# A change to a kernel

A Trainium2 kernel in Tile for eight cores. Each change is traced through the code before it is run; then its result is given, and at the end why.

## The inputs

From the reference program:

~~~python
kernel_name = 'mk_seq_preln_d1_jaxref_r2_cea20f'
~~~

The reference program's inputs, by name, type and shape, before any split over the cores:

~~~text
L0_attn_x: bfloat16 [4, 2048, 512]
L0_attn_ocr_context: bfloat16 [4, 1024, 512]
L0_attn_Wq: bfloat16 [512, 512]
L0_attn_bq: bfloat16 [512]
L0_attn_Wk: bfloat16 [512, 512]
L0_attn_bk: bfloat16 [512]
L0_attn_Wv: bfloat16 [512, 512]
L0_attn_bv: bfloat16 [512]
L0_attn_Wo: bfloat16 [512, 512]
L0_attn_bo: bfloat16 [512]
L0_attn_ocr_bias: bfloat16 [512]
L0_ffn_weight: bfloat16 [512, 512]
L0_ffn_bias: bfloat16 [512]
~~~

## The kernel

This version passes the check below.

~~~python
import math
from collections import deque
from contextlib import ExitStack
import ml_dtypes
import numpy as np
import concourse.bass as bass
from concourse import mybir
BF = mybir.dt.bfloat16
F32 = mybir.dt.float32
I32 = mybir.dt.int32
AF = mybir.ActivationFunctionType
ALU = mybir.AluOpType
AX = mybir.AxisListType
PSUM = bass.MemoryType.PSUM
D = 512
SCALE = 1.0 / math.sqrt(32.0)
BAND = 0.1
EPS = 1e-5
SAFE = 1e20
def input_shard_spec():
    return {}
def _band_table():
    m = np.ones((128, 132), np.float32)
    for k in range(128):
        m[k, k:k + 5] = math.exp(BAND)
    return m.astype(ml_dtypes.bfloat16)
def _shift_table():
    m = np.zeros((128, 132), np.float32)
    for q in range(128):
        m[q, q:q + 5] = BAND / SCALE
    return m
def _edge_table():
    t = np.ones((8, 128, 4), np.float32)
    e = math.exp(BAND)
    for r in range(8):
        if r % 2 == 0:
            t[r, 0, 0] = t[r, 0, 1] = t[r, 1, 1] = e
        else:
            t[r, 126, 2] = t[r, 127, 2] = t[r, 127, 3] = e
    return t.reshape(1024, 4).astype(ml_dtypes.bfloat16)
def kernel(tc, ins, outs):
    nc = tc.nc
    out = outs[0][:].flatten_outer_dims()
    xf = ins["L0_attn_x"][:].flatten_outer_dims()
    pid = nc.partition_id()
    other = (pid // 2) * 2048 + (1 - pid % 2) * 1024
    ident_d = nc.inline_tensor(np.eye(128, dtype=ml_dtypes.bfloat16), name="ident_c")
    band_d = nc.inline_tensor(_band_table(), name="band_c")
    edge_d = nc.inline_tensor(_edge_table(), name="edge_c")
    shift_d = nc.inline_tensor(_shift_table(), name="shift_c")
    ENG = mybir.EngineType
    outer = ExitStack()
    cp = outer.enter_context(tc.tile_pool(name="const", bufs=1))
    big = outer.enter_context(tc.tile_pool(name="big", bufs=1))
    with ExitStack() as st:
        wk = st.enter_context(tc.tile_pool(name="work", bufs=2))
        ep = st.enter_context(tc.tile_pool(name="exp", bufs=5))
        gp = st.enter_context(tc.tile_pool(name="gather", bufs=2))
        sps = st.enter_context(tc.tile_pool(name="sps", bufs=3, space=PSUM))
        ops = st.enter_context(tc.tile_pool(name="ops", bufs=1, space=PSUM))
        mps = st.enter_context(tc.tile_pool(name="mps", bufs=1, space=PSUM))
        xt = {}
        def load_x(t, eng):
            x_t = big.tile([128, 2, D], BF, name=f"x{t}")
            off = pid * 1024 + t * 128 if t < 8 else other + (t - 8) * 128
            eng.dma_start(out=x_t[:], in_=xf[bass.ds(off, 256), :].rearrange("(j p) f -> p j f", p=128))
            xt[t], xt[t + 1] = x_t[:, 0, :], x_t[:, 1, :]
        wrow = {}
        def load_w(nm, a, eng):
            w = wk.tile([128, D], BF, name="wraw", bufs=4)
            src = ins["L0_ffn_weight" if nm == "f" else f"L0_attn_W{nm}"]
            eng.dma_start(out=w[:], in_=src[a * 128:(a + 1) * 128, :])
            wrow[nm, a] = w
        def col(nm, key):
            b = cp.tile([128, 4], BF, name=nm)
            nc.sync.dma_start(out=b[:], in_=ins[key][:].rearrange("(g p) -> p g", p=128))
            return b
        def rowb(nm, key):
            b = cp.tile([128, D], BF, name=nm)
            nc.sync.dma_start(out=b[:], in_=ins[key][:].partition_broadcast(128))
            return b
        WT = {nm: big.tile([128, 4, D], BF, name=f"WT{nm}") for nm in "kqvof"}
        hT = big.tile([128, 4, 2048], BF, name="hT")
        KT = big.tile([128, 4, 2048], BF, name="KT")
        QT = big.tile([128, 4, 1024], BF, name="QT")
        V = big.tile([128, 16, D], BF, name="V")
        OT = big.tile([128, 4, 1024], BF, name="OT")
        acc_all = big.tile([128, 4, 2, 256], F32, name="acc")
        acc = [acc_all[:, c] for c in range(4)]
        ident = cp.tile([128, 128], BF, name="ident")
        band = cp.tile([128, 132], BF, name="band")
        edge = cp.tile([128, 4], BF, name="edge")
        load_x(0, nc.sync)
        nc.scalar.dma_start(out=ident[:], in_=ident_d[:, :])
        for nm in "kqv":
            load_w(nm, 0, nc.scalar)
        load_x(2, nc.sync)
        bk = col("bk", "L0_attn_bk")
        bq = col("bq", "L0_attn_bq")
        ob = col("ob", "L0_attn_ocr_bias")
        load_x(4, nc.sync)
        bv = rowb("bv", "L0_attn_bv")
        nc.sync.dma_start(out=band[:], in_=band_d[:, :])
        nc.sync.dma_start(out=edge[:], in_=edge_d[bass.ds(pid * 128, 128), :])
        for t in range(6, 16, 2):
            load_x(t, nc.sync)
        bo = rowb("bo", "L0_attn_bo")
        fb = rowb("fb", "L0_ffn_bias")
        for nm in "qkvo":
            lo = 0 if nm == "o" else 128
            for i in range(4):
                nc.sync.dma_start_transpose(out=WT[nm][:, i, lo:], in_=ins[f"L0_attn_W{nm}"][lo:, i * 128:(i + 1) * 128])
        for a in range(4):
            load_w("f", a, nc.sync)
        zero = cp.tile([128, D], BF, name="zero")
        nc.vector.memset(zero[:], 0.0)
        ones = cp.tile([128, 32], BF, name="ones")
        nc.vector.memset(ones[:], 1.0)
        spread = cp.tile([128, 256], F32, name="spread")
        nc.vector.memset(spread[:], 0.0)
        gflag = cp.tile([128, 2], F32, name="gflag")
        mhalf = cp.tile([128, 2], F32, name="mhalf")
        nc.vector.memset(mhalf[:], -0.5)
        bqf = cp.tile([128, 4], F32, name="bqf")
        bkf = cp.tile([128, 4], F32, name="bkf")
        def misc(shape, dt, pro=False):
            if pro:
                return sps.tile(shape, dt, name="pm", tag="S")
            return mps.tile(shape, dt, name="mm", tag="m")
        def copy(dst, src, eng):
            (nc.scalar.copy if eng == "a" else nc.vector.tensor_copy)(dst, src)
        def transpose4(src, dst, eng="v", pro=False):
            ps = misc([128, 4, 128], BF, pro)
            for i in range(4):
                nc.tensor.transpose(ps[:, i, :], src[:, i * 128:(i + 1) * 128], ident[:])
            copy(dst, ps[:], eng)
        def wt_block(nm, a, eng="v", src=None, pro=False):
            transpose4(wrow[nm, a] if src is None else src, WT[nm][:, :, a * 128:(a + 1) * 128], eng, pro)
        def stats(srcs, tag):
            n = len(srcs)
            mv = wk.tile([128, n, 2], F32, name="mv" + tag, bufs=3)
            for j, src in enumerate(srcs):
                s6 = wk.tile([128, 6], F32, name="s6" + tag, bufs=3)
                nc.vector.bn_stats(s6[:], src)
                nc.vector.bn_aggr(mv[:, j, :], s6[:])
            rs = wk.tile([128, n], F32, name="rs" + tag, bufs=3)
            nc.gpsimd.tensor_scalar(rs[:], mv[:, :, 1], EPS, None, op0=ALU.add)
            nc.gpsimd.tensor_tensor(rs[:], rs[:], mhalf[:, :n], op=ALU.pow)
            return mv, rs
        hs = {}
        lnst = {}
        def lns(p):
            lnst[p] = stats([xt[2 * p], xt[2 * p + 1]], "a")
        def lns1(p):
            lns(p)
        def lnh(p):
            mv, rs = lnst.pop(p)
            h = wk.tile([128, 2, D], BF, name="h", bufs=3)
            for j in range(2):
                nc.vector.tensor_scalar(h[:, j, :], xt[2 * p + j], mv[:, j, 0:1], rs[:, j:j + 1], op0=ALU.subtract, op1=ALU.mult)
            hs[p] = h
        def lnT(p, eng="v"):
            h = hs.pop(p)
            ps = misc([128, 4, 256], BF, p < 4)
            for j in range(2):
                for i in range(4):
                    nc.tensor.transpose(ps[:, i, j * 128:(j + 1) * 128], h[:, j, i * 128:(i + 1) * 128], ident[:])
            copy(hT[:, :, p * 256:(p + 1) * 256], ps[:], eng)
        cur = {}
        def mm4(ps, lhsT, rhs, start, stop):
            for j in range(4):
                nc.tensor.matmul(ps[32 * j:32 * j + 32], lhsT[:, 32 * j:32 * j + 32], rhs, start=start, stop=stop,
                                 skip_group_check=True)
        def mm_T(ps, nm, g, lo, n, rng=range(4)):
            for i in rng:
                mm4(ps, WT[nm][:, i, g * 128:(g + 1) * 128], hT[:, i, lo:lo + n], i == 0, i == 3)
        def evac_T(ps, nm, g, lo, n, eng="v"):
            dst, bias = (QT, bqf) if nm == "q" else (KT, bkf)
            if eng == "a":
                nc.scalar.activation(dst[:, g, lo:lo + n], ps, AF.Identity, bias=bias[:, g:g + 1])
            else:
                nc.vector.tensor_scalar(dst[:, g, lo:lo + n], ps, bias[:, g:g + 1], None, op0=ALU.add)
        def mm_V(ps, g, tiles):
            for j, t in enumerate(tiles):
                for i in range(4):
                    mm4(ps[:, j, :], hT[:, i, t * 128:(t + 1) * 128], WT["v"][:, i, g * 128:(g + 1) * 128], i == 0, i == 3)
        def evac_V(ps, g, t0, n):
            nc.vector.tensor_tensor(V[:, t0:t0 + n, g * 128:(g + 1) * 128], ps,
                                    bv[:, g * 128:(g + 1) * 128].unsqueeze(1).to_broadcast([128, n, 128]), op=ALU.add)
        def proj_T(nm, g, lo, n, part):
            if part == 0:
                cur[nm] = misc([128, 512], F32)
            mm_T(cur[nm][:], nm, g, lo, n, (0, 1) if part == 0 else (2, 3))
            if part:
                evac_T(cur[nm][:], nm, g, lo, n)
        def proj_V(g, t0, n, part):
            if part == 0:
                cur["v"] = misc([128, 4, 128], F32)
            mm_V(cur["v"][:, 2 * part:2 * part + 2], g, range(t0 + 2 * part, t0 + 2 * part + 2))
            if part:
                evac_V(cur["v"][:], g, t0, n)
        def kq(p, ea="v", eb="v", pro=False):
            ps = misc([128, 2, 256], F32)
            ps2 = misc([128, 256], F32, True)[:] if pro else ps[:, 1, :]
            mm_T(ps[:, 0, :], "k", 0, p * 256, 256)
            mm_T(ps2, "q", 0, p * 256, 256)
            evac_T(ps[:, 0, :], "k", 0, p * 256, 256, ea)
            evac_T(ps2, "q", 0, p * 256, 256, eb)
        def v01(_):
            ps = misc([128, 4, 128], F32)
            mm_V(ps, 0, range(4))
            evac_V(ps[:], 0, 0, 4)
        def vp(p):
            ps = misc([128, 2, 128], F32)
            mm_V(ps, 0, [2 * p, 2 * p + 1])
            evac_V(ps[:], 0, 2 * p, 2)
        def kp_(p):
            ps = misc([128, 256], F32)
            mm_T(ps[:], "k", 0, p * 256, 256)
            evac_T(ps[:], "k", 0, p * 256, 256)
        units = []
        done = {}
        def visit(g, q0, qn, kts, mode=""):
            nk = 512 // qn
            for i in range(0, len(kts), nk):
                units.append((g, q0, qn, kts[i:i + nk], i == 0, i + nk >= len(kts), mode))
        def kpairs(a, b):
            return list(range(2 * a, 2 * b))
        visit(0, 0, 256, kpairs(0, 2), "A")
        visit(0, 256, 256, kpairs(0, 3), "A")
        visit(0, 512, 256, kpairs(0, 4), "A")
        visit(0, 768, 256, kpairs(0, 4), "A")
        visit(0, 0, 256, kpairs(2, 8), "B")
        visit(0, 256, 256, kpairs(3, 8), "B")
        visit(0, 512, 256, kpairs(4, 8), "B")
        visit(0, 768, 256, kpairs(4, 8), "B")
        ALL = list(range(16))
        for c, g in [(0, 1), (1, 1), (2, 1), (0, 2), (1, 2), (0, 3), (1, 3), (2, 2), (2, 3)]:
            visit(g, c * 256, 256, ALL)
            if g == 3:
                done[len(units) - 1] = [2 * c, 2 * c + 1]
        for t in (6, 7):
            for g in (1, 2, 3):
                visit(g, t * 128, 128, ALL)
            done[len(units) - 1] = [t]
        NU = len(units)
        Es, Ss = {}, {}
        def qk(u):
            g, q0, qn, kts = units[u][:4]
            for hp in range(2):
                S = sps.tile([128, 2, len(kts), qn], F32, name="S", tag="S")
                Ss[u, hp] = S
            for k, kt in enumerate(kts):
                for hh in range(4):
                    nc.tensor.matmul(Ss[u, hh // 2][:, hh % 2, k, :], KT[32 * hh:32 * hh + 32, g, kt * 128:(kt + 1) * 128],
                                     QT[32 * hh:32 * hh + 32, g, q0:q0 + qn], start=True, stop=True)
        def exps(u):
            E = ep.tile([128, 4, len(units[u][3]), units[u][2]], BF, name="E", tag="E")
            Es[u] = E
            for hp in range(2):
                nc.scalar.activation(E[:, hp * 2:hp * 2 + 2], Ss.pop((u, hp))[:], AF.Exp, scale=SCALE)
        def bands(u):
            g, q0, qn, kts = units[u][:4]
            E = Es[u]
            for k, kt in enumerate(kts):
                lo, hi = max(kt * 128 - 2, q0), min(kt * 128 + 130, q0 + qn)
                todo = []
                if kt < 8 and lo < hi:
                    o = lo - (kt * 128 - 2)
                    todo.append((lo - q0, hi - q0, band[:, o:o + hi - lo]))
                if kt == 8 and q0 + qn == 1024:
                    todo.append((qn - 2, qn, edge[:, 0:2]))
                if kt == 15 and q0 == 0:
                    todo.append((0, 2, edge[:, 2:4]))
                for a, b, m in todo:
                    sl = E[:, :, k, a:b]
                    nc.vector.tensor_tensor(sl, sl, m.unsqueeze(1).to_broadcast([128, 4, b - a]), op=ALU.mult)
                    debt[0] += 0.06 + (b - a) * 0.0022
        def pv(u):
            g, q0, qn, kts, first, last, mode = units[u]
            E = Es.pop(u)
            if first:
                cur["o"] = ops.tile([128, 2, 256], F32, name="O")
            O = cur["o"]
            for k, kt in enumerate(kts):
                end = last and k == len(kts) - 1
                for hh in range(4):
                    nc.tensor.matmul(O[32 * hh:32 * hh + 32, 0, 0:qn], V[:, kt, g * 128 + hh * 32:g * 128 + hh * 32 + 32],
                                     E[:, hh, k, :], start=(first and k == 0), stop=end, skip_group_check=True)
                for hh in range(4):
                    nc.tensor.matmul(O[32 * hh:32 * hh + 32, 1, 0:qn], ones[:], E[:, hh, k, :],
                                     start=False, stop=end, skip_group_check=True)
        debt = [0.0]
        dq = deque()
        def fin(u, tail=False):
            g, q0, qn, kts, first, last, mode = units[u]
            if not last:
                return
            O = cur["o"]
            debt[0] += 0.65
            if mode == "A":
                nc.vector.tensor_copy(acc[q0 // 256], O[:])
                return
            if mode == "B":
                od = acc[q0 // 256]
                nc.vector.tensor_tensor(od, od, O[:], op=ALU.add)
            else:
                od = wk.tile([128, 2, 256], F32, name="od")
                nc.vector.tensor_copy(od[:, :, :qn], O[:, :, :qn])
            rc = wk.tile([128, 256], F32, name="rc")
            for q in range(0, qn, 128):
                dq.append(lambda q=q: nc.vector.reciprocal(rc[:, q:q + 128], od[:, 1, q:q + 128]))
            def scale():
                eng = nc.vector if tail else nc.gpsimd
                eng.tensor_tensor(OT[:, g, q0:q0 + qn], od[:, 0, :qn], rc[:, :qn], op=ALU.mult)
                nc.gpsimd.tensor_tensor(spread[:, :qn], spread[:, :qn], od[:, 1, :qn], op=ALU.add)
                nc.gpsimd.tensor_tensor(spread[:, :qn], spread[:, :qn], rc[:, :qn], op=ALU.add)
            dq.append(scale)
        def quant(src, dst, tag, eng=None):
            peng = eng or nc.gpsimd
            s3 = src.rearrange("p (b k) -> p b k", k=32)
            am = wk.tile([128, 16], F32, name="am" + tag)
            sc = wk.tile([128, 16], F32, name="sc" + tag)
            y = wk.tile([128, 16, 32], F32, name="y" + tag)
            m = wk.tile([128, 16, 32], F32, name="m" + tag)
            inv = wk.tile([128, 16], F32, name="inv" + tag)
            nc.vector.tensor_reduce(am[:], s3, axis=AX.X, op=ALU.max, apply_absolute_value=True)
            nc.vector.tensor_scalar(sc[:], am[:], 1.0 / 7.5, 1e-30, op0=ALU.mult, op1=ALU.max)
            nc.vector.reciprocal(inv[:], sc[:])
            peng.tensor_tensor(y[:], s3, inv[:].unsqueeze(2).to_broadcast([128, 16, 32]), op=ALU.mult)
            yield
            nc.vector.tensor_scalar(m[:].bitcast(I32), y[:].bitcast(I32), 0x7F800000, None, op0=ALU.bitwise_and)
            nc.vector.tensor_scalar(m[:], m[:], 1.0, 1.5 * 2.0 ** 20, op0=ALU.max, op1=ALU.mult)
            yield
            nc.vector.tensor_tensor(y[:], y[:], m[:], op=ALU.add)
            nc.vector.tensor_tensor(y[:], y[:], m[:], op=ALU.subtract)
            peng.tensor_tensor(dst.rearrange("p (b k) -> p b k", k=32), y[:],
                               sc[:].unsqueeze(2).to_broadcast([128, 16, 32]), op=ALU.mult)
            yield
        ov = out.rearrange("(r t p) f -> p r t f", r=8, p=128)
        flags = {}
        def send(t, mine):
            every = gp.tile([128, 8, D], BF, name="every")
            with tc.collective(replica_groups=[list(range(8))], shared_outs=[every[:]], sems=1) as cc:
                (recv,) = cc.sems
                inc = cc.remote_dma_broadcast_einops(every[:], mine[:], remote_sem=recv, repeat="R p f -> S p R f")
                cc.wait_inc(recv, inc, acquire=[every[:]])
            nc.sync.dma_start(out=ov[:, :, t, :], in_=every[:])
        def ffn(t, pro=False):
            s = {}
            def xb():
                s["xb"] = wk.tile([128, D], F32, name="xb")
                nc.gpsimd.tensor_tensor(s["xb"][:], xt[t], bo[:], op=ALU.add)
            def wo(lo, hi):
                if lo == 0:
                    s["A"] = misc([128, 512], F32, pro)
                for g in range(lo, hi):
                    mm4(s["A"], OT[:, g, t * 128:(t + 1) * 128], WT["o"][:, g, :], g == 0, g == 3)
            def x1():
                s["x1"] = wk.tile([128, D], F32, name="x1")
                nc.vector.tensor_tensor(s["x1"][:], s["A"][:], s["xb"][:], op=ALU.add)
                s["mv"], s["rs"] = stats([s["x1"][:]], "f")
            def a0():
                xb()
                wo(0, 2)
            def a1():
                wo(2, 4)
                x1()
            def d0():
                s["h2"] = wk.tile([128, D], F32, name="h2")
                nc.vector.tensor_scalar(s["h2"][:], s["x1"][:], s["mv"][:, 0, 0:1], s["rs"][:, 0:1], op0=ALU.subtract, op1=ALU.mult)
                s["xd"] = wk.tile([128, D], BF, name="xd")
                s["q"] = quant(s["h2"][:], s["xd"][:], "f", nc.vector if pro else None)
                next(s["q"])
                s["x1b"] = wk.tile([128, D], F32, name="x1b")
                nc.gpsimd.tensor_tensor(s["x1b"][:], s["x1"][:], fb[:], op=ALU.add)
            def tr():
                s["xdT"] = wk.tile([128, 4, 128], BF, name="xdT")
                transpose4(s["xd"], s["xdT"][:], "v", pro)
            def f0():
                s["F"] = misc([128, 512], F32, pro)
                for i in range(2):
                    mm4(s["F"], s["xdT"][:, i, :], WT["f"][:, i, :], i == 0, False)
            def f1():
                for i in range(2, 4):
                    mm4(s["F"], s["xdT"][:, i, :], WT["f"][:, i, :], False, i == 3)
                mine = gp.tile([128, D], BF, name="mine")
                nc.vector.tensor_tensor(mine[:], s["F"][:], s["x1b"][:], op=ALU.add)
                send(t, mine)
            def f_tail():
                F = [misc([128, 256], F32, True) for _ in range(2)]
                mine = gp.tile([128, 2, 258], BF, name="mine2", bufs=1)
                nc.vector.tensor_copy(mine[:, 0, 256:258], gflag[:])
                for j in range(2):
                    for i in range(4):
                        mm4(F[j], s["xdT"][:, i, :], WT["f"][:, i, j * 256:(j + 1) * 256], i == 0, i == 3)
                    nc.vector.tensor_tensor(mine[:, j, 0:256], F[j][:], s["x1b"][:, j * 256:(j + 1) * 256], op=ALU.add)
                room = hT[:].rearrange("p a b -> p (a b)")
                every = [room[:, 4096 * j:4096 * j + 8 * w].rearrange("p (r f) -> p r f", r=8) for j, w in enumerate((258, 256))]
                with tc.collective(replica_groups=[list(range(8))], shared_outs=every, sems=2) as cc:
                    incs = [cc.remote_dma_broadcast_einops(every[j], mine[:, j, 0:258 - 2 * j], remote_sem=cc.sems[j],
                                                           repeat="R p f -> S p R f") for j in range(2)]
                    for j in range(2):
                        cc.wait_inc(cc.sems[j], incs[j], acquire=[every[j]])
                flags["every"] = every[0]
                for j in range(2):
                    nc.sync.dma_start(out=ov[:, :, t, j * 256:(j + 1) * 256], in_=every[j][:, :, 0:256])
            nq = lambda: next(s["q"])
            if pro:
                def head():
                    wo(3, 4)
                    x1()
                    top = wk.tile([128, 1], F32, name="top")
                    nc.vector.tensor_reduce(top[:], spread[:], axis=AX.X, op=ALU.max)
                    nc.vector.tensor_scalar(gflag[:], top[:].to_broadcast([128, 2]), SAFE, -1.0, op0=ALU.is_le, op1=ALU.mult)
                    nc.vector.tensor_scalar(gflag[:], gflag[:], 1.0, None, op0=ALU.add)
                def rest():
                    d0()
                    nq()
                    nq()
                    tr()
                    f_tail()
                return xb, lambda: wo(0, 3), head, rest
            return deque([("A", a0, 0, 0), ("B", a1, 1.3, 0.9), ("d", d0, 1.45, 1.2), ("d", nq, 0.75, 0.1), ("d", nq, 1.3, 1.2),
                          ("P", tr, 0.35, 0.3), ("A", f0, 0, 0), ("B", f1, 0.65, 0)])
        def wf_block(a):
            s = {}
            def q0():
                s["wd"] = wk.tile([128, D], BF, name="wd", bufs=4)
                s["q"] = quant(wrow["f", a][:], s["wd"][:], "f", nc.vector)
                next(s["q"])
            nq = lambda: next(s["q"])
            return [("d", q0, 1.6, 0.1), ("d", nq, 0.75, 0.1), ("d", nq, 1.9, 0.1)], ("P", lambda: wt_block("f", a, src=s["wd"]), 0.35, 0)
        first_use = {}
        for u, (g, q0, qn, kts, *_r) in enumerate(units):
            first_use.setdefault((g, "c", q0 // 512), u)
            for kt in kts:
                first_use.setdefault((g, "k", kt // 4), u)
        def proj_pieces(g):
            out_ = []
            def add(dl, fn, *args):
                out_.append((dl, ("A", lambda: fn(*args, 0), 0, 0)))
                out_.append((dl, ("B", lambda: fn(*args, 1), 0.65, 0)))
            for b in range(2):
                add(min(first_use[g, "c", b] - 2, first_use[g, "k", 3] + 1), proj_T, "q", g, b * 512, 512)
            for b in range(4):
                add(first_use[g, "k", b] - 2, proj_T, "k", g, b * 512, 512)
                add(first_use[g, "k", b], proj_V, g, b * 4, 4)
            return out_
        early = {
            0: [(v01, 0), (lnT, 2), (lns1, 3)], 1: [(kq, 2), (lnh, 3)], 2: [(vp, 2), (lnT, 3), (lns1, 4)], 3: [(kq, 3), (lnh, 4)],
            4: [(vp, 3), (lns1, 5)], 5: [(lnT, 4), (lnh, 5)], 6: [(kp_, 4), (lns1, 6)], 7: [(vp, 4)], 8: [(lnT, 5), (lnh, 6)],
            9: [(kp_, 5), (lns1, 7)], 10: [(vp, 5)], 11: [(lnT, 6), (lnh, 7)], 12: [(kp_, 6)], 13: [(vp, 6)], 14: [(lnT, 7)],
            15: [(kp_, 7)], 16: [(vp, 7)],
        }
        T_MAIN = 17
        LIMIT = 1.2
        HEAT = 20
        with tc.manual_schedule(engines={ENG.PE, ENG.Activation, ENG.DVE, ENG.Pool}):
            warm = misc([128, 512], F32)
            def heat(n):
                for _ in range(n):
                    nc.tensor.matmul(warm[:], zero[:, :128], zero[:], start=True, stop=True, skip_group_check=True)
            pre = wk.tile([128, 1], F32, name="pre")
            nc.scalar.activation(pre[:], mhalf[:, 0:1], AF.Exp)
            heat(10)
            lns(0)
            lns(1)
            wt_block("k", 0, "a", pro=True)
            wt_block("q", 0, "a", pro=True)
            nc.gpsimd.tensor_copy(bkf[:], bk[:])
            nc.gpsimd.tensor_tensor(bqf[:], bq[:], ob[:], op=ALU.add)
            heat(6)
            lnh(0)
            lnT(0)
            heat(3)
            lnh(1)
            wt_block("v", 0, "a", pro=True)
            lns(2)
            kq(0, "a", "v", True)
            lnT(1)
            qk(0)
            exps(0)
            kq(1)
            lnh(2)
            mp = sorted((p for g in (1, 2, 3) for p in proj_pieces(g)), key=lambda p: p[0])
            due = deque(p[0] for p in mp)
            main = deque(p[1] for p in mp)
            wfq = deque()
            for a in range(4):
                d_, p_ = wf_block(a)
                wfq.extend(d_)
                main.append(p_)
            lists = [main, wfq]
            tail_xb, tail_wo, tail_head, tail_rest = ffn(7, True)
            lock = None
            keep = []
            ready = {}
            def step(u, kinds):
                nonlocal lock
                pe = 0
                for L in list(lists):
                    if not L:
                        lists.remove(L)
                        continue
                    if L is wfq and u < 24:
                        continue
                    kind, fn, cost, lat = L[0]
                    if (kind == "d") != (kinds == "d") or any(L is x for x in stepped) or u < ready.get(id(L), 0):
                        continue
                    if kind == "d":
                        if debt[0] >= LIMIT:
                            continue
                    elif pe or (lock is not None and lock is not L):
                        continue
                    else:
                        pe = 1
                        lock = L if kind == "A" else None
                    debt[0] += cost
                    if cost and L is not main:
                        ready[id(L)] = u + max(1, math.ceil((debt[0] + lat) / 1.81))
                    L.popleft()
                    stepped.append(L)
                    fn()
            start_at = {}
            for u in range(NU):
                stepped = []
                debt[0] = max(0.0, debt[0] - 1.81)
                if u:
                    exps(u)
                if u + 1 < NU:
                    qk(u + 1)
                if u > 1:
                    pv(u - 2)
                    fin(u - 2)
                    if u - 2 in done:
                        start_at[u + 1 + units[u - 2][2] // 128] = done[u - 2]
                if u > 0:
                    bands(u - 1)
                if dq:
                    dq.popleft()()
                    debt[0] += 0.87
                if u in start_at:
                    keep.extend(ffn(t) for t in start_at[u])
                    lists.extend(keep[-len(start_at[u]):])
                for fn, p in early.get(u, ()):
                    fn(p)
                if u == 120:
                    tail_xb()
                if u >= T_MAIN:
                    step(u, "d")
                    step(u, "p")
                    while len(due) > len(main):
                        due.popleft()
                    while due and due[0] <= u and len(due) <= len(main):
                        due.popleft()
                        kind, fn = main.popleft()[:2]
                        fn()
                        lock = main if kind == "A" else None
            bands(NU - 1)
            pv(NU - 2)
            fin(NU - 2)
            tail_wo()
            pv(NU - 1)
            fin(NU - 1, True)
            while dq:
                dq.popleft()()
            tail_head()
            u = NU
            while lists:
                u += 9
                debt[0] = 0
                stepped = []
                step(u, "d")
                step(u, "p")
            warm = misc([128, 512], F32, True)
            heat(HEAT)
            tail_rest()
            anyf = wk.tile([128, 1], F32, name="anyf")
            nc.vector.tensor_reduce(anyf[:], flags["every"][:, :, 256], axis=AX.X, op=ALU.max)
            anyb = wk.tile([128, 1], BF, name="anyb")
            nc.vector.tensor_copy(anyb[:], anyf[:])
            fps = misc([128, 512], F32, True)
            nc.tensor.matmul(fps[0:32, 0:1], ones[:], anyb[:], start=True, stop=True)
            flag_i = cp.tile([1, 1], I32, name="flag_i")
            nc.vector.tensor_copy(flag_i[:], fps[0:1, 0:1])
    unsafe = nc.values_load(flag_i[0:1, 0:1], min_val=0, max_val=128)
    with tc.If(unsafe > 0):
        _exact(tc, out, xf, cp, dict(WT=WT, KT=KT, V=V, hT=hT, ident=ident, bq=bqf, bk=bkf, bv=bv, bo=bo, fb=fb, mhalf=mhalf),
               shift_d)
    outer.close()
def _quant_block(nc, wk, src, dst):
    s3 = src.rearrange("p (b k) -> p b k", k=32)
    am = wk.tile([128, 16], F32, name="am")
    sc = wk.tile([128, 16], F32, name="sc")
    inv = wk.tile([128, 16], F32, name="inv")
    y = wk.tile([128, 16, 32], F32, name="y")
    m = wk.tile([128, 16, 32], F32, name="m")
    nc.vector.tensor_reduce(am[:], s3, axis=AX.X, op=ALU.max, apply_absolute_value=True)
    nc.vector.tensor_scalar(sc[:], am[:], 1.0 / 7.5, 1e-30, op0=ALU.mult, op1=ALU.max)
    nc.vector.reciprocal(inv[:], sc[:])
    nc.vector.tensor_tensor(y[:], s3, inv[:].unsqueeze(2).to_broadcast([128, 16, 32]), op=ALU.mult)
    nc.vector.tensor_scalar(m[:].bitcast(I32), y[:].bitcast(I32), 0x7F800000, None, op0=ALU.bitwise_and)
    nc.vector.tensor_scalar(m[:], m[:], 1.0, 1.5 * 2.0 ** 20, op0=ALU.max, op1=ALU.mult)
    nc.vector.tensor_tensor(y[:], y[:], m[:], op=ALU.add)
    nc.vector.tensor_tensor(y[:], y[:], m[:], op=ALU.subtract)
    nc.vector.tensor_tensor(dst.rearrange("p (b k) -> p b k", k=32), y[:],
                            sc[:].unsqueeze(2).to_broadcast([128, 16, 32]), op=ALU.mult)
def _exact(tc, out, xf, cp, T, shift_d):
    nc = tc.nc
    WT, KT, V, hT, ident = T["WT"], T["KT"], T["V"], T["hT"], T["ident"]
    with ExitStack() as st:
        c1 = st.enter_context(tc.tile_pool(name="xconst", bufs=1))
        wk = st.enter_context(tc.tile_pool(name="xwork", bufs=1))
        ps = st.enter_context(tc.tile_pool(name="xps", bufs=2, space=PSUM))
        shift = c1.tile([128, 132], F32, name="shift")
        nc.sync.dma_start(out=shift[:], in_=shift_d[:, :])
        S = c1.tile([128, 2056], F32, name="Sx")
        nc.vector.memset(S[:], 0.0)
        def norm(src, dst):
            s6 = wk.tile([128, 6], F32, name="s6")
            mv = wk.tile([128, 2], F32, name="mv")
            rs = wk.tile([128, 1], F32, name="rs")
            nc.vector.bn_stats(s6[:], src)
            nc.vector.bn_aggr(mv[:], s6[:])
            nc.gpsimd.tensor_scalar(rs[:], mv[:, 1:2], EPS, None, op0=ALU.add)
            nc.gpsimd.tensor_tensor(rs[:], rs[:], T["mhalf"][:, 0:1], op=ALU.pow)
            nc.vector.tensor_scalar(dst, src, mv[:, 0:1], rs[:], op0=ALU.subtract, op1=ALU.mult)
        def transpose(src, dst, n):
            p = ps.tile([128, 4, 128], BF, name="tp")
            for i in range(n):
                nc.tensor.transpose(p[:, i, :], src[:, i * 128:(i + 1) * 128], ident[:])
            nc.vector.tensor_copy(dst, p[:, 0:n, :])
        with tc.For_i(0, 8192, 2048) as b0:
            for t in range(16):
                x = wk.tile([128, D], BF, name="x", bufs=2)
                nc.sync.dma_start(out=x[:], in_=xf[bass.ds(b0 + t * 128, 128), :])
                h = wk.tile([128, D], BF, name="h")
                norm(x[:], h[:])
                transpose(h, hT[:, :, t * 128:(t + 1) * 128], 4)
            for g in range(4):
                for b in range(4):
                    p = ps.tile([128, 512], F32, name="p")
                    for i in range(4):
                        nc.tensor.matmul(p[:], WT["k"][:, i, g * 128:(g + 1) * 128], hT[:, i, b * 512:(b + 1) * 512],
                                         start=(i == 0), stop=(i == 3))
                    nc.vector.tensor_scalar(KT[:, g, b * 512:(b + 1) * 512], p[:], T["bk"][:, g:g + 1], None, op0=ALU.add)
            for t in range(16):
                p = ps.tile([128, 512], F32, name="p")
                for i in range(4):
                    nc.tensor.matmul(p[:], hT[:, i, t * 128:(t + 1) * 128], WT["v"][:, i, :], start=(i == 0), stop=(i == 3))
                nc.vector.tensor_tensor(V[:, t, :], p[:], T["bv"][:], op=ALU.add)
            with tc.For_i(0, 2048, 128) as q0:
                qt = wk.tile([128, 4, 128], BF, name="qt")
                hq = wk.tile([128, 4, 128], BF, name="hq")
                nc.vector.tensor_copy(hq[:], hT[:, :, bass.ds(q0, 128)])
                for g in range(4):
                    p = ps.tile([128, 512], F32, name="p")
                    for i in range(4):
                        nc.tensor.matmul(p[:, 0:128], WT["q"][:, i, g * 128:(g + 1) * 128], hq[:, i, :],
                                         start=(i == 0), stop=(i == 3))
                    nc.vector.tensor_scalar(qt[:, g, :], p[:, 0:128], T["bq"][:, g:g + 1], None, op0=ALU.add)
                O = wk.tile([128, D], BF, name="O")
                for hd in range(16):
                    g, r = hd // 4, 32 * (hd % 4)
                    for b in range(4):
                        p = ps.tile([128, 512], F32, name="p")
                        nc.tensor.matmul(p[:], qt[r:r + 32, g, :], KT[r:r + 32, g, b * 512:(b + 1) * 512], start=True, stop=True)
                        nc.vector.tensor_copy(S[:, 4 + b * 512:4 + (b + 1) * 512], p[:])
                    diag = S[:, bass.ds(q0 + 2, 132)]
                    nc.vector.tensor_tensor(diag, diag, shift[:], op=ALU.add)
                    mx = wk.tile([128, 1], F32, name="mx")
                    nc.vector.tensor_reduce(mx[:], S[:, 4:2052], axis=AX.X, op=ALU.max)
                    nc.vector.tensor_scalar(mx[:], mx[:], -SCALE, None, op0=ALU.mult)
                    P = wk.tile([128, 2048], BF, name="P")
                    den = wk.tile([128, 1], F32, name="den")
                    nc.scalar.activation(P[:], S[:, 4:2052], AF.Exp, bias=mx[:], scale=SCALE, accum_out=den[:])
                    nc.vector.reciprocal(den[:], den[:])
                    PT = wk.tile([128, 16, 128], BF, name="PT")
                    for b in range(4):
                        transpose(P[:, b * 512:(b + 1) * 512], PT[:, b * 4:(b + 1) * 4, :], 4)
                    p = ps.tile([128, 512], F32, name="p")
                    for t in range(16):
                        nc.tensor.matmul(p[:, 0:32], PT[:, t, :], V[:, t, hd * 32:(hd + 1) * 32], start=(t == 0), stop=(t == 15))
                    nc.vector.tensor_scalar(O[:, hd * 32:(hd + 1) * 32], p[:, 0:32], den[:], None, op0=ALU.mult)
                OTt = wk.tile([128, 4, 128], BF, name="OTt")
                transpose(O, OTt[:], 4)
                A = ps.tile([128, 512], F32, name="p")
                for g in range(4):
                    nc.tensor.matmul(A[:], OTt[:, g, :], WT["o"][:, g, :], start=(g == 0), stop=(g == 3))
                x = wk.tile([128, D], BF, name="xq")
                nc.sync.dma_start(out=x[:], in_=xf[bass.ds(b0 + q0, 128), :])
                x1 = wk.tile([128, D], F32, name="x1")
                nc.vector.tensor_tensor(x1[:], A[:], T["bo"][:], op=ALU.add)
                nc.vector.tensor_tensor(x1[:], x1[:], x[:], op=ALU.add)
                h2 = wk.tile([128, D], F32, name="h2")
                norm(x1[:], h2[:])
                xd = wk.tile([128, D], BF, name="xd")
                _quant_block(nc, wk, h2[:], xd[:])
                xdT = wk.tile([128, 4, 128], BF, name="xdT")
                transpose(xd, xdT[:], 4)
                F = ps.tile([128, 512], F32, name="p")
                for i in range(4):
                    nc.tensor.matmul(F[:], xdT[:, i, :], WT["f"][:, i, :], start=(i == 0), stop=(i == 3))
                nc.vector.tensor_tensor(x1[:], x1[:], T["fb"][:], op=ALU.add)
                y = wk.tile([128, D], BF, name="yo")
                nc.vector.tensor_tensor(y[:], F[:], x1[:], op=ALU.add)
                nc.sync.dma_start(out=out[bass.ds(b0 + q0, 128), :], in_=y[:])
~~~

## The check

Each version is built for the chip and then run in the instruction-level simulator with its race detector on. The run must end, and the outputs must be finite and agree with the reference within bounds. A version can fail by a data race, a semaphore race, a deadlock, NaN or inf, wrong values, a read of memory that it has not written, or a refusal by the build. The simulator fills memory that was never written with NaN and refuses most reads of bytes that still belong to an earlier tile. Tile gives a tile its slot at its first write; tiles of one tag take their slots in the order in which the code first writes them, while other ready work may be reordered; a deadlock over slots is found when the kernel is built. The race detector takes semaphore waits and drains, with what follows from them, as order. Queue order serves between TensorE's matmuls and transposes, except in the row-tile case below; on another engine it does not order a compute instruction's write after an earlier compute instruction's read, whatever the distance. It also counts as data races, when nothing orders them, two engines on one PSUM bank and 32-partition quadrant, reads included; two matmuls from different row tiles of one tiling mode into one bank and quadrant; and two Pool instructions in which different Q7 cores both read or both write the same 16 partitions, the cores being counted from each operand's start partition. A wait on an engine's compute instruction covers its earlier compute instructions. Most reads of SBUF or PSUM bytes last written under another tensor's name are refused, padding included.

## Change 1, to the kernel above

~~~diff
--- before.py
+++ after.py
@@ -317,7 +317,6 @@
                 nc.gpsimd.tensor_tensor(spread[:, :qn], spread[:, :qn], rc[:, :qn], op=ALU.add)
             dq.append(scale)
         def quant(src, dst, tag, eng=None):
-            peng = eng or nc.gpsimd
             s3 = src.rearrange("p (b k) -> p b k", k=32)
             am = wk.tile([128, 16], F32, name="am" + tag)
             sc = wk.tile([128, 16], F32, name="sc" + tag)
@@ -327,18 +326,20 @@
             nc.vector.tensor_reduce(am[:], s3, axis=AX.X, op=ALU.max, apply_absolute_value=True)
             nc.vector.tensor_scalar(sc[:], am[:], 1.0 / 7.5, 1e-30, op0=ALU.mult, op1=ALU.max)
             nc.vector.reciprocal(inv[:], sc[:])
-            peng.tensor_tensor(y[:], s3, inv[:].unsqueeze(2).to_broadcast([128, 16, 32]), op=ALU.mult)
+            (eng or side[0]).tensor_tensor(y[:], s3, inv[:].unsqueeze(2).to_broadcast([128, 16, 32]), op=ALU.mult)
             yield
             nc.vector.tensor_scalar(m[:].bitcast(I32), y[:].bitcast(I32), 0x7F800000, None, op0=ALU.bitwise_and)
             nc.vector.tensor_scalar(m[:], m[:], 1.0, 1.5 * 2.0 ** 20, op0=ALU.max, op1=ALU.mult)
             yield
             nc.vector.tensor_tensor(y[:], y[:], m[:], op=ALU.add)
             nc.vector.tensor_tensor(y[:], y[:], m[:], op=ALU.subtract)
-            peng.tensor_tensor(dst.rearrange("p (b k) -> p b k", k=32), y[:],
-                               sc[:].unsqueeze(2).to_broadcast([128, 16, 32]), op=ALU.mult)
+            (eng or side[0]).tensor_tensor(dst.rearrange("p (b k) -> p b k", k=32), y[:],
+                                           sc[:].unsqueeze(2).to_broadcast([128, 16, 32]), op=ALU.mult)
             yield
         ov = out.rearrange("(r t p) f -> p r t f", r=8, p=128)
         flags = {}
+        side = [nc.gpsimd]
+        pend = deque()
         def send(t, mine):
             every = gp.tile([128, 8, D], BF, name="every")
             with tc.collective(replica_groups=[list(range(8))], shared_outs=[every[:]], sems=1) as cc:
@@ -384,10 +385,11 @@
             def f1():
                 for i in range(2, 4):
                     mm4(s["F"], s["xdT"][:, i, :], WT["f"][:, i, :], False, i == 3)
-                mine = gp.tile([128, D], BF, name="mine")
+                mine = gp.tile([128, D], BF, name="mine", bufs=3)
                 nc.vector.tensor_tensor(mine[:], s["F"][:], s["x1b"][:], op=ALU.add)
-                send(t, mine)
+                pend.append((t, mine))
             def f_tail():
+                last_send = flags["send"]
                 F = [misc([128, 256], F32, True) for _ in range(2)]
                 mine = gp.tile([128, 2, 258], BF, name="mine2", bufs=1)
                 nc.vector.tensor_copy(mine[:, 0, 256:258], gflag[:])
@@ -395,17 +397,12 @@
                     for i in range(4):
                         mm4(F[j], s["xdT"][:, i, :], WT["f"][:, i, j * 256:(j + 1) * 256], i == 0, i == 3)
                     nc.vector.tensor_tensor(mine[:, j, 0:256], F[j][:], s["x1b"][:, j * 256:(j + 1) * 256], op=ALU.add)
-                room = hT[:].rearrange("p a b -> p (a b)")
-                every = [room[:, 4096 * j:4096 * j + 8 * w].rearrange("p (r f) -> p r f", r=8) for j, w in enumerate((258, 256))]
-                with tc.collective(replica_groups=[list(range(8))], shared_outs=every, sems=2) as cc:
-                    incs = [cc.remote_dma_broadcast_einops(every[j], mine[:, j, 0:258 - 2 * j], remote_sem=cc.sems[j],
-                                                           repeat="R p f -> S p R f") for j in range(2)]
-                    for j in range(2):
-                        cc.wait_inc(cc.sems[j], incs[j], acquire=[every[j]])
+                for j in range(2):
+                    last_send(flags["out7"][j], mine[:, j, 0:258 - 2 * j], len(flags["late"]) + j)
+                every = flags["out7"]
                 flags["every"] = every[0]
-                for j in range(2):
-                    nc.sync.dma_start(out=ov[:, :, t, j * 256:(j + 1) * 256], in_=every[j][:, :, 0:256])
-            nq = lambda: next(s["q"])
+            def nq():
+                next(s["q"])
             if pro:
                 def head():
                     wo(3, 4)
@@ -414,13 +411,7 @@
                     nc.vector.tensor_reduce(top[:], spread[:], axis=AX.X, op=ALU.max)
                     nc.vector.tensor_scalar(gflag[:], top[:].to_broadcast([128, 2]), SAFE, -1.0, op0=ALU.is_le, op1=ALU.mult)
                     nc.vector.tensor_scalar(gflag[:], gflag[:], 1.0, None, op0=ALU.add)
-                def rest():
-                    d0()
-                    nq()
-                    nq()
-                    tr()
-                    f_tail()
-                return xb, lambda: wo(0, 3), head, rest
+                return xb, lambda: wo(0, 3), head, (d0, nq, nq, tr, f_tail)
             return deque([("A", a0, 0, 0), ("B", a1, 1.3, 0.9), ("d", d0, 1.45, 1.2), ("d", nq, 0.75, 0.1), ("d", nq, 1.3, 1.2),
                           ("P", tr, 0.35, 0.3), ("A", f0, 0, 0), ("B", f1, 0.65, 0)])
         def wf_block(a):
@@ -495,6 +486,7 @@
             tail_xb, tail_wo, tail_head, tail_rest = ffn(7, True)
             lock = None
             keep = []
+            sent = 0
             ready = {}
             def step(u, kinds):
                 nonlocal lock
@@ -522,6 +514,14 @@
                     L.popleft()
                     stepped.append(L)
                     fn()
+            def flush(u):
+                nonlocal stepped
+                debt[0] = 0
+                stepped = []
+                step(u, "d")
+                step(u, "p")
+            owner = {}
+            stepped = []
             start_at = {}
             for u in range(NU):
                 stepped = []
@@ -543,10 +543,14 @@
                 if u in start_at:
                     keep.extend(ffn(t) for t in start_at[u])
                     lists.extend(keep[-len(start_at[u]):])
+                    owner.update((id(L), t) for L, t in zip(keep[-len(start_at[u]):], start_at[u]))
                 for fn, p in early.get(u, ()):
                     fn(p)
                 if u == 120:
                     tail_xb()
+                if pend and u >= sent + 5 and u < NU - 2:
+                    send(*pend.popleft())
+                    sent = u
                 if u >= T_MAIN:
                     step(u, "d")
                     step(u, "p")
@@ -566,16 +570,53 @@
             while dq:
                 dq.popleft()()
             tail_head()
+            room = hT[:].rearrange("p a b -> p (a b)")
+            flags["out7"] = [room[:, 4096 * j:4096 * j + 8 * w].rearrange("p (r f) -> p r f", r=8) for j, w in enumerate((258, 256))]
+            late = [t for t, _ in pend]
+            for L in lists:
+                if L and L is not main and L is not wfq:
+                    late.append(owner[id(L)])
+            kroom = KT[:].rearrange("p a b -> p (a b)")
+            flags["late"] = {}
+            for i, t in enumerate(late):
+                if i < 2:
+                    flags["late"][t] = kroom[:, 4096 * i:4096 * (i + 1)].rearrange("p (r f) -> p r f", r=8)
+                else:
+                    flags["late"][t] = gp.tile([128, 8, D], BF, name="every")[:]
+            cc_ctx = tc.collective(replica_groups=[list(range(8))], shared_outs=list(flags["late"].values()) + flags["out7"],
+                                   sems=len(late) + 2)
+            cc = cc_ctx.__enter__()
+            incs = []
+            def last_send(dst, src, i):
+                incs.append((i, cc.remote_dma_broadcast_einops(dst, src, remote_sem=cc.sems[i], repeat="R p f -> S p R f"), dst))
+            flags["send"] = last_send
+            def flush_sends():
+                while pend:
+                    t, mine = pend.popleft()
+                    last_send(flags["late"][t], mine[:], late.index(t))
+            side[0] = nc.vector
             u = NU
-            while lists:
-                u += 9
-                debt[0] = 0
-                stepped = []
-                step(u, "d")
-                step(u, "p")
-            warm = misc([128, 512], F32, True)
-            heat(HEAT)
-            tail_rest()
+            rest = deque(tail_rest)
+            while rest:
+                if len(rest) == 1:
+                    while lists:
+                        flush(u)
+                        u += 9
+                    flush_sends()
+                    if HEAT:
+                        pass
+                elif lists:
+                    flush(u)
+                    u += 9
+                    flush_sends()
+                rest.popleft()()
+            for i, inc, dst in incs:
+                cc.wait_inc(cc.sems[i], inc, acquire=[dst])
+            cc_ctx.__exit__(None, None, None)
+            for t in late:
+                nc.sync.dma_start(out=ov[:, :, t, :], in_=flags["late"][t])
+            for j in range(2):
+                nc.sync.dma_start(out=ov[:, :, 7, j * 256:(j + 1) * 256], in_=flags["out7"][j][:, :, 0:256])
             anyf = wk.tile([128, 1], F32, name="anyf")
             nc.vector.tensor_reduce(anyf[:], flags["every"][:, :, 256], axis=AX.X, op=ALU.max)
             anyb = wk.tile([128, 1], BF, name="anyb")
~~~

### Trace

1. Hunks in order.
- `quant`: `peng` is replaced by `(eng or side[0])`, read when the generator runs. The replaced operations touch `yf`, `invf`, `scf`, the source and the `xd`/`wd` tiles.
- `side` and `pend` are new Python objects.
- `f1`: `mine` goes to `bufs=3`, and its send becomes `pend.append((t, mine))`.
- `f_tail`: its own collective becomes `last_send` calls, and its output DMAs move out.
- `nq` becomes a def, and `rest` becomes a tuple of five stages.
- `sent`, `flush`, `owner` and a first `stepped` are added.
- Main loop: one paced `send` at most every five units.
- Tail: one collective over pieces of `KT`, `gp` tiles and `hT`, interleaved with the remaining ffn stages. The heating matmuls go.

2. Names. `flush` has `nonlocal stepped`, which `kernel` binds by `stepped = []`. `step` reads the same variable. `flags["send"]` is read by `f_tail` only when the last element of `rest` runs, after `flags["send"] = last_send`. `flags["every"]` is set in `f_tail` before `anyf`. `last_send` closes over `kernel`'s `cc`, while `send` has its own local `cc`. All names are bound in time.

3. Unit count. Mode A gives 2+3+4+4 = 13 and mode B gives 6+5+4+4 = 19. Nine full visits give 72, and six 128-wide visits of four give 24. NU = 128. Tiles 0,1 come due with (0,3) and 2,3 eight units later. Tiles 4,5 are done at unit 103, pv'd at u = 105, started at 108. Tile 6 is done at unit 115, pv'd at 117, started at 119. Tile 7 is the tail, since unit 127 is never handled inside the loop.

4. Does `late` name every tile not yet sent? It takes the keys in `pend`, then `owner[id(L)]` for each non-empty ffn list. `f1` is the last entry of its deque, so a non-empty list has not yet appended to `pend`, and an empty one already has. The two sets are disjoint and complete. `keep` holds the deques, so no `id` is reused. Main-loop sends take their entry out of `pend` by `popleft` before `late` is built, so nothing is sent twice.

5. `mine` slots: can a fourth `mine` be written while three wait unsent, with the releasing send later in order? Tiles 0,1 finish roughly a dozen units after their start, 2,3 about eight units later, and one send goes every five units. Tiles 4,5 start sixteen units after 2,3. By rough pacing (debt 1.81 per unit, ffn cost about 5.8) tile 4 ends near u = 120, 5 near 123, and 6 near or after 128. Tiles 0 to 3 are then long sent. At most three of 4, 5, 6 are pending, which three slots hold. The pacing is an estimate, so a small doubt stays.

6. Work tiles with two slots in the interleaved tail. `rest` runs flush, `d0`(7), flush, `nq`, flush, `nq`, flush, `tr`, then all remaining lists, then `f_tail`. Could three quants hold `yf` at once? Tile 5 must be past its quant by 128 under the estimate, leaving 6 and 7: two slots. `xd` is first written by the last `quant` step, so it takes its slot late. `x1b` lives from `d0` to `f1`: if 5 has not reached `f1`, the write for 7 waits on Pool for the DVE add of tile 5. That add needs PE matmuls and DVE work. With `side[0] = nc.vector` the outstanding quant steps of 5 and 6 are on DVE, and the `rs` operations of 7 were queued earlier in `tail_head`. No cycle forms there.

7. PSUM in the interleaving. Lists use `misc` with `pro` false, tag `m`, one slot, held from A to B under `lock`. Tile 7 uses tag `S` with three slots: `A` is read by `x1` in `tail_head`, then the transpose tile, then two `F` tiles and `fps`. Each is read before its slot is needed again. The two streams share no bank, because two live tiles never do. Removing `warm` and `heat(HEAT)` takes away no value that anything reads.

8. Generator counts. `quant` yields three times. `d0` does one `next` and two `nq` follow, both for 7 and for the lists. A generator begun with Pool may finish its last multiply on DVE. Both operands are SBUF tiles starting at partition 0, legal on either engine, and Tile places the semaphore between the engines.

9. Receive buffers. `KT` is 4×2048 = 8192 elements per partition; two pieces of 8×512 = 4096 fill [0,4096) and [4096,8192). `hT` holds 8×258 = 2064 at 0 and 2048 at 4096. A third late tile takes an `every` slot of `gp`, whose earlier holder is emptied by an output DMA already in the code. The three shapes match the sources of width 512, 258 and 256.

10. Can a peer write into `KT` before this core's PE has read it? The last reader is `qk(127)`, traced at u = 126, and `hT`'s readers are the projections, earlier still. Both precede `cc_ctx.__enter__()`, which names these views in `shared_outs`; Tile tracks the accesses of the tiles named there. No later code touches `KT` or `hT` before the acquires, and `_exact` rewrites both before reading. The Trainium skill does not say how the collective's ready handshake is built, so that part rests on the printed `shared_outs`.

11. Semaphores. Sems 0..len(late)-1 are indexed by `late.index(t)`, and the last two by `len(flags["late"]) + j`. Each index is used by exactly one broadcast and one `wait_inc`. Sharing one semaphore between two of this core's broadcasts in flight, the danger that the Trainium skill's DMA page names, does not arise. Every core builds the same program, so indices agree. All `last_send` calls precede the waits, and the six or so output DMAs follow the acquires of their buffers.

12. Order of waiting. Could the open collective block Pool while a peer needs that Pool's work? Entry needs only each peer to reach entry, which depends on work before it. Later Pool work (`x1b`, perhaps `rs` of 6) follows a handshake all cores complete. The `wait_inc` calls come after every send.

13. Space in bytes per partition. `big`: 110592. `const`: about 6016. `work`: about 50368. `exp`: 5×4096 = 20480. `gather`: 2×8192 + 3×1024 + 1056 = 20512. The sum is 207968. The Trainium skill's SBUF page leaves about 208 KiB = 212992. It fits, with some 5000 bytes over, the growth being 1024.

14. Output coverage. Tiles 0..6 leave through `send` or the `late` loop, and tile 7 through the two 256-column halves. The flag sits in column 256 of `every[0]`, written from `gflag` and sent in the 258-wide piece. Values are unchanged.

15. Weighing. No certain fault was found. The riskiest new access is the peers' write into `KT`, closed by `shared_outs=list(flags["late"].values()) + flags["out7"]` after the last `qk`. Residual risk lies in a slot deadlock if the pacing leaves more ffns in flight than estimated, and in the manually entered collective. The forecast is a pass.

Verdict before the run: it passes the check (chance of passing: 73 in 100).

### Result

The version passed the check.

## Why change 1 passed

A near version deadlocked:

~~~text
concourse.bass_interp.DeadlockException: Deadlock detected!
Tile every_7171 (needed by I-7172, InstRemoteDMABroadcastHostgenTriggerAnt from kernel.py::582) is waiting for a slot of tag 'every' (without tag= or offset=, a tile's tag is its name) of pool 'gather' (bufs=2); all of that tag's slots are held by every_7169, every_7170.
Tile mine_7248 (needed by I-7249, InstTensorTensor from kernel.py::389) is waiting for a slot of tag 'mine' (without tag= or offset=, a tile's tag is its name) of pool 'gather' (bufs=2); all of that tag's slots are held by mine_6779, mine_7209.
If the tiles on a line above must be live at the same time, raise bufs= for their tag or give some of them another tag.
[cut]
~~~

From that version to this one (the hunks that bear on the fault; 2 others are left out):

~~~diff
--- before.py
+++ after.py
@@ -386,5 +386,5 @@
                 for i in range(2, 4):
                     mm4(s["F"], s["xdT"][:, i, :], WT["f"][:, i, :], False, i == 3)
-                mine = gp.tile([128, D], BF, name="mine")
+                mine = gp.tile([128, D], BF, name="mine", bufs=3)
                 nc.vector.tensor_tensor(mine[:], s["F"][:], s["x1b"][:], op=ALU.add)
                 pend.append((t, mine))
@@ -549,5 +549,5 @@
                 if u == 120:
                     tail_xb()
-                if pend and u >= sent + 5 and u < NU - 6:
+                if pend and u >= sent + 5 and u < NU - 2:
                     send(*pend.popleft())
                     sent = u
@@ -577,6 +577,12 @@
                 if L and L is not main and L is not wfq:
                     late.append(owner[id(L)])
-            flags["late"] = {t: gp.tile([128, 8, D], BF, name="every") for t in late}
-            cc_ctx = tc.collective(replica_groups=[list(range(8))], shared_outs=[e[:] for e in flags["late"].values()] + flags["out7"],
+            kroom = KT[:].rearrange("p a b -> p (a b)")
+            flags["late"] = {}
+            for i, t in enumerate(late):
+                if i < 2:
+                    flags["late"][t] = kroom[:, 4096 * i:4096 * (i + 1)].rearrange("p (r f) -> p r f", r=8)
+                else:
+                    flags["late"][t] = gp.tile([128, 8, D], BF, name="every")[:]
+            cc_ctx = tc.collective(replica_groups=[list(range(8))], shared_outs=list(flags["late"].values()) + flags["out7"],
                                    sems=len(late) + 2)
             cc = cc_ctx.__enter__()
~~~

The near version broke on slots for the receive buffers of the late tiles. All of them are named in `shared_outs` and are released only by the output DMAs at the end, so they are live together.

The near version took each from `gp.tile([128, 8, D], BF, name="every")`, a tag with two slots. Its message shows the third, `every_7171`, needed by the broadcast trigger I-7172 while `every_7169` and `every_7170` hold both. Those two are freed only by DMAs that follow the same collective: a cycle.

Here `if i < 2:` places the first two in `kroom`, 2 × 4096 = 8192 elements, all of `KT`, whose last reader `qk(127)` is traced before the collective. A third finds an `every` slot that earlier `send` output DMAs free.

The second line, `mine_7248` behind `mine_6779` and `mine_7209`, likely follows: the sends that read `mine` are stuck behind the trigger. `bufs=3` gives three late tiles a slot each. `u < NU - 2` allows one more paced send; whether one happens is not shown.

The rule, live tiles of a tag cannot exceed `bufs`, comes from the message.

The trace in hindsight. The forecast was right. Steps 5 and 9 decided it, though step 15 ranked the slot deadlock only as residual and no step asked what three `every` tiles at once would do.

Step 5's "5 near 123" is likely false: three late tiles, with `mine_7209` and `mine_7248` numbered after `every_7171`, put two `f1` calls in the tail. Its three-slot conclusion stands. Step 6's "past its quant by 128" rests on that guess.

Step 11's "six or so output DMAs" is a little high: three late tiles and two halves make at most five.

Step 13's 207968 recounts correctly and leaves about 4,800 of about 212,800 spare. In step 12, `wait_inc` holds no engine by default, which closes its question more firmly. The pass settles the slot and collective doubts for the simulator; a chip run is not run.

To carry over. When several receive buffers join one collective and are released only after it, count them against `bufs` of their tag, and do the same for source tiles whose sends wait behind it. If a dead tile is reused instead, check that its last reader precedes the collective.
